# A change to a kernel

A Trainium2 kernel in raw Bass. Each change is traced through the code before it is run; then its result is given, and at the end why.

## The inputs

From the reference program:

~~~python
kernel_name = 'mk_gnn_preln_d4_gnn_r8_15e052'
~~~

The reference program's inputs, by name, type and shape:

~~~text
x: float32 [6250, 128]
src: int32 [100000]
dst: int32 [100000]
L0_gnn_W_neigh: float32 [128, 128]
L0_gnn_b_neigh: float32 [128]
L0_gnn_W_edge: float32 [128, 256]
L0_gnn_b_edge: float32 [128]
L0_gnn_W_lin: float32 [128, 256]
L0_gnn_b_lin: float32 [128]
L1_gnn_Wq: float32 [2, 128, 128]
L1_gnn_bq: float32 [2, 128]
L1_gnn_Wk: float32 [2, 128, 128]
L1_gnn_bk: float32 [2, 128]
L1_gnn_Wv: float32 [2, 128, 128]
L1_gnn_bv: float32 [2, 128]
L1_gnn_Wo: float32 [2, 128, 128]
L1_gnn_bo: float32 [2, 128]
L1_gnn_Wpos: float32 [2, 128, 128]
L1_gnn_bpos: float32 [2, 128]
L1_gnn_Wdeg: float32 [2, 1, 128]
L1_gnn_bdeg: float32 [2, 128]
L1_gnn_ln1_g: float32 [2, 128]
L1_gnn_ln1_b: float32 [2, 128]
L1_gnn_ln2_g: float32 [2, 128]
L1_gnn_ln2_b: float32 [2, 128]
L1_gnn_W1: float32 [2, 128, 512]
L1_gnn_b1: float32 [2, 512]
L1_gnn_W2: float32 [2, 512, 128]
L1_gnn_b2: float32 [2, 128]
L2_gnn_weight: float32 [128, 128]
L2_gnn_bias: float32 [128]
L3_gnn_W1: float32 [128, 128]
L3_gnn_b1: float32 [128]
L3_gnn_W2: float32 [128, 64]
L3_gnn_b2: float32 [64]
L3_gnn_Wd: float32 [64, 128]
L3_gnn_bd: float32 [128]
~~~

## The kernel

This version passes the check below. Parts that the changes do not touch are left out, as marked.

~~~python
import concourse.bass as bass
# ... lines 2 to 7 stand in the diff
AX = mybir.AxisListType
P = 128
N, E, D = 6250, 100000, 128
HEADS, HD, FF, DZ = 8, 16, 512, 64
NT = -(-N // P)
LAST = N - (NT - 1) * P
TG = 7
NG = NT // TG
assert NG * TG == NT
# ... lines 17 to 36 stand in the diff
class Events(dict):
    pass
def wait(eng, s, what, value, slot=None):
    if isinstance(value, int) and value <= 0:
        return
    eng.wait_ge(s[what] if slot is None else s[what][slot], value + s.base[what])
def gated(eng, passed):
    eng.sem_inc(passed)
class Chain:
    def __init__(self, eng, sem, per, base=0):
        self.eng, self.sem, self.per, self.base = eng, sem, per, base
    def turn(self, g):
        self.start, self.k = g * self.per + self.base, 0
    def link(self, ins):
        self.k += 1
        ins.then_inc(self.sem, 1)
        self.eng.wait_ge(self.sem, self.start + self.k)
    def end(self):
        assert self.k == self.per, (self.base, self.k, self.per)
def build(nc, a, out, debug=None):
    with ExitStack() as ctx:
        def sb(name, shape, dt=F32):
            return ctx.enter_context(nc.sbuf_tensor(name, shape, dt))
        def sem(name):
            return ctx.enter_context(nc.semaphore(name))
# ... lines 62 to 68 stand in the diff
        ACC = sb("ACC", [P, NT * AW])
# ... lines 70 to 84 stand in the diff
        WF2 = sb("WF2", [P, FF // P, D])
        B1T = sb("B1T", [P, FF // P])
        BL1 = sb("BL1", [P, 10, D])
        BIAS = sb("BIAS", [P, 5, D])
        COLUMNS = sb("COLUMNS", [P, 6])
        NODE = sb("NODE", [P, 8, NT])
        OUTD, IND, DEGN, RO, RI, DI, TMPN, MASK = (NODE[:, i, :] for i in range(8))
        ST = sb("ST", [P, TG, 6])
        MV = sb("MV", [P, TG, 2])
        RSTD = sb("RSTD", [P, TG])
        SD = sb("SD", [P, TG])
        EPS = sb("EPS", [P, 1])
        CT = sb("CT", [P, 2, TG])
# ... lines 98 to 105 left out
        M = SCR[:, 5120:5120 + 2 * S4 * L1W].rearrange("p (r s w) -> p r s w", r=2, s=S4)
# ... lines 107 to 110 left out
        XN = tmp(0).rearrange("p (t d) -> p t d", t=TG)
        XP = tmp(1).rearrange("p (t d) -> p t d", t=TG)
# ... lines 113 to 116 left out
        XB = ACC[:, NT * L1W:NT * L1W + TG * D].rearrange("p (t d) -> p t d", t=TG)
        XG = ACC[:, NT * L1W + TG * D:NT * L1W + 2 * TG * D].rearrange("p (t d) -> p t d", t=TG)
# ... lines 119 to 143 stand in the diff
        def end_phase(eng, key):
            n = phase[key] = phase.get(key, 0) + 1
# ... lines 146 to 159 left out
        column = {n: COLUMNS[:, i:i + 1] for i, n in enumerate(L1COLUMNS + ["b31", "b32"])}
# ... lines 161 to 167 left out
            return s.unsqueeze(3).broadcast_to([P, s.shape[1], HEADS, HD])
        def heads(ap):
# ... lines 170 to 182 stand in the diff
        once = ("oh", "tr", "oht", "exp", "prod", "att", "ex", "msg", "agg")
        names = dict(oh="onehot_built", tr="onehot_transposed", oht="onehot_t_copied",
                     exp="rows_expanded", prod="products_ready", red="products_reduced", att="scores_ready",
                     ex="exp_ready", msg="messages_ready", agg="edges_summed", acc="sums_added")
        sems = {k: sem(v) for k, v in names.items()}
        sems["staged"] = [sem(f"indices_staged{u}") for u in range(4)]
        sems["gath"] = [sem(f"gathered{u}") for u in range(4)]
# ... lines 190 to 197 left out
        ps, base = {}, dict.fromkeys(list(sems), 0)
# ... lines 199 to 208 left out
        meaning = dict(mv="variance_ready", sd="deviation_ready", h="h_ready", t="transposed", tc="transposed_copied", mm="product_ready", hp="table_rows",
# ... lines 210 to 213 left out
                       at="aggregate_transposed", atc="aggregate_t_copied", o="projected", hid="hidden_ready",
# ... lines 215 to 231 left out
        deg_step, deg_sum, deg_tot = sem("deg_step"), sem("deg_sum"), sem("deg_tot")
        out_done = sem("out_done")
        dD_pre = [sem(f"bias_step{l}") for l in range(2)]
        root_in, root_out = sem("root_operand_ready"), sem("root_ready")
        ind_step = sem("indegree_step")
# ... lines 237 to 248 left out
        def step_tiles(eng, o, gi):
            _, tiles = nc.values_load_multi_w_load_instructions(
                TILE[o][0:1, bass.ds(gi * S4, S4)], engines=(eng.engine,), min_val=0, max_val=NT - 1,
                skip_runtime_bounds_check_because="a count of the NT buckets that start by the step, less one")
            return tiles
        TABLE = {"diff": (tab_h, D), "att0": (tab_kv, 2 * D), "att1": (tab_kv, 2 * D), "conv": (tab_h, D),
                 "gcn1": (tab_h, D), "gcn2": (tab_z, DZ)}
        @block.sync
# ... lines 257 to 272 stand in the diff
                with sp.Fori(0, NG) as g:
                    wait(sp, s, ready, g + 1)
                    sp.dma_start(view[:, bass.ds(g * TG, TG), :], src).then_inc(s["st"], 16)
                    wait(sp, s, "st", (g + 1) * 16)
                    sp.sem_inc(s["free"])
            def load_l1(l):
                for n in L1MATS:
                    sp.dma_start(l1mat[n], a[n][l]).then_inc(w_l1, 16)
                for n in L1ROWS:
                    v = a[n][l, 0] if n == "Wdeg" else a[n][l]
                    sp.dma_start(row[n], v.partition_broadcast(P)).then_inc(w_l1, 16)
                for n in L1COLUMNS:
                    sp.dma_start(column[n], a[n][l].rearrange("(k one) -> k one", one=1)).then_inc(w_l1, 16)
                sp.dma_start(WF1[:, :], a["W1"][l]).then_inc(w_l1, 16)
                sp.dma_start(WF2[:, :, :], a["W2"][l].rearrange("(c k) d -> k c d", k=P)).then_inc(w_l1, 16)
                sp.dma_start(B1T[:, :], a["b1t"][l]).then_inc(w_l1, 16)
# ... lines 289 to 300 stand in the diff
                    for u in range(4):
                        load(it, u, False)
# ... lines 303 to 323 stand in the diff
                end_phase(sp, "sp")
                if l == 0:
# ... lines 326 to 336 left out
            sp.dma_start(out[(NT - 1) * P:N, :], X[0:LAST, NT - 1, :]).then_inc(out_done, 16)
            sp.wait_ge(out_done, 32)
        @block.gpsimd
        def _(pool):
            n = [0]
            def step(ins):
                n[0] += 1
                ins.then_inc(const_step, 1)
                pool.wait_ge(const_step, n[0])
            nc.gpsimd.memset(IDENT[:, :], 0.0)
# ... lines 347 to 353 stand in the diff
                                allow_small_or_imprecise_dtypes=True))
            step(nc.gpsimd.iota(IOTAS, [[1, STEPS]], base=0, channel_multiplier=0,
                                allow_small_or_imprecise_dtypes=True))
            step(nc.gpsimd.affine_select(out=IDENT[:, :], in_=IDENT[:, :], compare_op=ALU.not_equal, fill=1.0,
                                         base=0, pattern=[[-1, P]], channel_multiplier=1))
            step(nc.gpsimd.affine_select(out=BEFORE, in_=BEFORE, compare_op=ALU.is_gt, fill=0.0,
                                         base=0, pattern=[[1, P]], channel_multiplier=-1))
            nc.gpsimd.affine_select(out=MASK, in_=MASK, compare_op=ALU.is_gt, fill=0.0,
                                    base=N, pattern=[[-P, NT]], channel_multiplier=-1).then_inc(const_ready, 1)
            pool.wait_ge(list_cleared, 32)
# ... lines 364 to 414 stand in the diff
                    gated(pool, passed)
                    for q in range(PB // S4):
                        if not (first and u == 0):
                            wait(pool, s, freed, b * (PB // S4) + (q - 3))
                            gated(pool, passed)
# ... lines 420 to 445 stand in the diff
                end_phase(pool, "pool")
            gathers("conv", 1)
# ... lines 448 to 450 left out
            gathers("gcn2", 1)
            end_phase(pool, "pool")
# ... lines 453 to 470 stand in the diff
                if sig is not None:
                    ins.then_inc(sig, 1)
            def products(dst, pairs, sig):
                for j in range(TG):
                    for k, (t, w) in enumerate(pairs):
                        ins = nc.tensor.matmul(dst[:, j, :], t(j), w, start=k == 0, stop=k == len(pairs) - 1)
                if sig is not None:
# ... lines 478 to 491 stand in the diff
                w = {"att": L1W, "diff": D}.get(kind, TABLE[name][1])
                G = Gn
                def transpose(it, u):
                    gi = it * 4 + u
                    wait(pe, s, "oh", gi + 1)
                    wait(pe, s, "oht", gi - 1)
                    for j in range(S4):
                        ins = nc.tensor.transpose(R[0][:, (u % 2) * 512 + j * P:(u % 2) * 512 + (j + 1) * P],
                                                  OH[:, u % 4, j, :], IDENT[:, :])
                    ins.then_inc(s["tr"], 1)
                def expand(it, u):
                    gi = it * 4 + u
                    tiles = step_tiles(pe, o, gi)
                    wait(pe, s, "oht", gi + 1)
                    wait(pe, s, "att", gi - 1)
                    for j in range(S4):
                        ins = nc.tensor.matmul(R[1][:, (u % 2) * 512 + j * P:(u % 2) * 512 + (j + 1) * P],
                                               OHT[:, u % 2, j, :], Qf[:, bass.ds(tiles[j] * D, D)],
                                               start=True, stop=True)
                    ins.then_inc(s["exp"], 1)
                def summed(it, u):
# ... lines 513 to 519 left out
                    for j in range(S4):
                        oh = OH[:, u % 4, j, :]
                        at = j * 512 if kind == "diff" else u % 2 * 1024 + j * 256
                        dst = SUMS[:, at:at + w]
                        if kind == "att":
                            ins = nc.tensor.matmul(dst, oh, M[:, u % 2, j, :], start=True, stop=True)
                        else:
                            ins = nc.tensor.matmul(dst, oh, G[:, u, j, 0:w], start=True, stop=True)
                        if kind == "diff":
                            ins = nc.tensor.matmul(SUMS[:, at + D:at + AW], oh, M[:, u % 2, j, 0:D + 1],
# ... lines 530 to 698 left out
        def _(act):
# ... lines 700 to 705 left out
            def copied(dst, src, s, ready, done, g, k=P, how=ACT.Copy, **operands):
                wait(act, s, ready, g + 1)
                nc.scalar.activation(dst[0:k, :], src[0:k, 0:TG * D], how, **operands).then_inc(s[done], 1)
            def deviation(s, n):
                wait(act, s, "mv", n + 1)
                nc.scalar.activation(SD[:, :], MV[:, :, 1], ACT.Sqrt, bias=EPS[:, 0:1]).then_inc(s["sd"], 1)
# ... lines 712 to 717 stand in the diff
                copied(T1, R[0], dA, "t", "tc", g)
            end_phase(act, "act")
            def edge_pass(name):
                s, kind = ps[name], kind_of(name)
                def copy(it, u):
# ... lines 723 to 725 left out
                    nc.scalar.activation(OHT[:, u % 2, :, :].rearrange("p s w -> p (s w)"),
                                         R[0][:, (u % 2) * 512:(u % 2) * 512 + 512], ACT.Copy).then_inc(s["oht"], 1)
# ... lines 728 to 760 left out
            for l in range(2):
# ... lines 762 to 787 left out
                def gelu(g, *cs):
                    half = TG * P // 2
# ... lines 790 to 834 left out
        def _(dve):
            V = nc.vector
            def copied(dst, src):
# ... lines 838 to 927 stand in the diff
                    ins = V.bn_stats(ST[:, j, :], src(j))
                c.link(ins)
                gated(dve, passed)
                for j in range(TG):
                    ins = V.bn_aggr(MV[:, j, :], ST[:, j, :])
                ins.then_inc(s["mv"], 1)
                wait(dve, s, "sd", n + 1)
                c.link(V.reciprocal(RSTD[:, :], SD[:, :]))
                for j in range(TG):
                    ins = V.tensor_scalar(dst[:, j, :], src(j), MV[:, j, 0:1], RSTD[:, j:j + 1],
# ... lines 938 to 942 left out
            def turn_of(t, g):
                return t[:, bass.ds(g * TG, TG), :]
            def tile_in(t, g):
                return lambda j: t[:, bass.ds(g * TG + j, 1), :].rearrange("p t d -> p (t d)")
# ... lines 947 to 953 stand in the diff
                c.turn(g)
                layer_norm(c, dA, g, tile_in(X, g), XN)
                signal(V.tensor_scalar(XN[:, :, :], XN[:, :, :], 0.0, None, ALU.max), dA, "h", g)
                c.link(copied(turn_of(Y, g), XN[:, :, :]))
                wait(dve, dA, "mm", g + 1)
                wait(dve, dA, "free", g + 1)
# ... lines 960 to 971 stand in the diff
            def edge_pass(name, o):
                s, kind = ps[name], kind_of(name)
                w = {"att": L1W, "diff": AW}.get(kind, TABLE[name][1])
                G = Gw if kind == "att" else Gn
# ... lines 976 to 980 left out
                def add(it, u, tiles, j):
# ... lines 982 to 984 left out
                    wait(dve, s, "acc", gi * S4 + j)
                    at = j * 512 if kind == "diff" else u % 2 * 1024 + j * 256
                    dst = ACC[:, bass.ds(tiles[j] * w, w)]
                    V.tensor_tensor(dst, dst, SUMS[:, at:at + w], ALU.add).then_inc(s["acc"], 1)
                def body(it, u):
# ... lines 990 to 992 left out
                    tiles = None
                    if not (isinstance(gi, int) and gi == 0):
                        tiles = step_tiles(dve, o, before[0] * 4 + before[1])
                    def sums(*js):
# ... lines 997 to 1037 left out
                tiles = step_tiles(dve, o, GROUPS - 1)
# ... lines 1039 to 1079 left out
            for l in range(2):
# ... lines 1081 to 1096 left out
                def placed(g):
# ... lines 1098 to 1101 left out
                    for j in range(TG):
                        ins = V.scalar_tensor_tensor(XP[:, j, :], row["Wdeg"], CT[:, 0, j:j + 1], XP[:, j, :],
# ... lines 1104 to 1131 left out
                    projected(g)
                placed(NG - 1)
# ... lines 1134 to 1141 stand in the diff
                    c.turn(0)
                    c.link(V.tensor_copy(IND, accv[L1W][:, :, D + HEADS]))
# ... lines 1144 to 1290 left out
~~~

## The check

Each version is built for the chip and then run in the instruction-level simulator with its race detector on. The run must end, and the outputs must be finite and agree with the reference within bounds. A version can fail by a data race, a semaphore race, a deadlock, NaN or inf, wrong values, a read of memory that it has not written, or a refusal by the build. The simulator fills memory that was never written with NaN and refuses most reads of bytes that still belong to an earlier tile.

## Change 1, to the kernel above

~~~diff
--- before.py
+++ after.py
@@ -2,6 +2,8 @@
 from concourse import mybir
 from contextlib import ExitStack
 F32 = mybir.dt.float32
+F16 = mybir.dt.float16
+U16 = mybir.dt.uint16
 I32 = mybir.dt.int32
 ALU = mybir.AluOpType
 ACT = mybir.ActivationFunctionType
@@ -17,20 +19,21 @@
 SB = 28
 EC = -(-E // (P * 2 * SB)) * 2 * SB
 EFULL, EREST = E // EC, E % EC
-RB = 7
-assert NT % RB == 0
-PARTS = (0, 2, 7, EC // (2 * SB))
-EARLY = 14
 S4 = 4
 PB = 16
 STEPS = -(-((E - NT) // P + NT) // (2 * PB)) * 2 * PB
 GROUPS = STEPS // S4
 GTURNS = STEPS // PB // 4
-TURNS = [EC // (2 * SB), (EC - EARLY * (GTURNS - 1)) // (2 * SB)]
-assert TURNS[1] * 2 * SB + EARLY * (GTURNS - 1) == EC
+COLS = [EC, STEPS]
+SENT = [280, 280]
+RING = 8
+HALF = RING // 2
+assert all(n % (2 * SB) == 0 and (c - n) % RING == 0 for c, n in zip(COLS, SENT))
+VALID = 1 << 20
+LOW = 10
 AW = 2 * D + 1
 L1W = D + HEADS + 1
-OUT_OF_RANGE = 1 << 20
+UNPLACED = float(1 << 27)
 ENGINES = 5
 CHAIN = {"a": 5, "b": 10, "d0": 3, "e0": 4, "d1": 3, "e1": 4, "f": 4, "g": 0, "h": 0}
 TAIL = {"d0": 7, "e0": 2, "d1": 7, "e1": 6, "f": 1, "g": 1, "h": 1}
@@ -62,7 +65,7 @@
         tab_h = nc.dram_tensor("tab_h", (NT * P, D), F32, kind="Internal").ap()
         tab_kv = nc.dram_tensor("tab_kv", (NT * P, 2 * D), F32, kind="Internal").ap()
         tab_z = nc.dram_tensor("tab_z", (NT * P, DZ), F32, kind="Internal").ap()
-        lists = [nc.dram_tensor(f"list{o}", (P * STEPS, 2), I32, kind="Internal").ap() for o in range(2)]
+        lists = [nc.dram_tensor(f"list{o}", (P * STEPS, 1), I32, kind="Internal").ap() for o in range(2)]
         X = sb("X", [P, NT, D])
         Y = sb("Y", [P, NT, D])
         Q = sb("Q", [P, NT, D])
@@ -70,15 +73,15 @@
         accv = {w: ACC[:, 0:NT * w].rearrange("p (t w) -> p t w", w=w) for w in (AW, L1W, D, DZ)}
         LO = [sb(f"LO{o}", [P, STEPS]) for o in range(2)]
         TILE = [sb(f"TILE{o}", [1, STEPS], I32) for o in range(2)]
-        RECS = sb("RECS", [P, 3, EC], I32)
+        IDX = [sb(f"IDX{o}", [P, STEPS], I32) for o in range(2)]
         SCR = sb("SCR", [P, 7296])
         IOTA = sb("IOTA", [P, P])
         IDENT = sb("IDENT", [P, P])
         ONES = sb("ONES", [P, P])
         ZERO = sb("ZERO", [P, D])
-        STAGE = sb("STAGE", [P, 4, PB, 2], I32)
+        STAGE = sb("STAGE", [P, 4, PB], I32)
         SLOTS = sb("SLOTS", [P, 2, SB], I32)
-        PAIRS = sb("PAIRS", [P, 2, SB, 2], I32)
+        CODES = sb("CODES", [P, 2, SB], I32)
         WMAT = sb("WMAT", [P, 11, D])
         WL1 = sb("WL1", [P, 5, D])
         WF1 = sb("WF1", [P, FF])
@@ -119,25 +122,36 @@
         HS = tmp(5).rearrange("p (t d) -> p t d", t=TG)
         HS64 = tmp(5)[:, 0:TG * DZ].rearrange("p (t d) -> p t d", t=TG)
         Z64 = tmp(6)[:, 0:TG * DZ].rearrange("p (t d) -> p t d", t=TG)
-        LIST = SCR[:, 5376:5376 + 2 * STEPS].bitcast(I32).rearrange("p (s two) -> p s two", two=2)
-        col = [ACC[:, i * EC:(i + 1) * EC] for i in range(16)]
-        SRCI, DSTI = col[0].bitcast(I32), col[1].bitcast(I32)
-        HII, HI, RANK = col[2].bitcast(I32), col[3], col[6]
-        EQS, CUMS = (col[4], col[13]), (col[5], col[14])
-        SLOT, VAL, LOC = ([col[i].bitcast(I32), RECS[:, k, :]] for k, i in enumerate((7, 8, 9)))
-        POSA, POSB = col[13].bitcast(I32), col[14].bitcast(I32)
         Qf = Q[:, :, :].rearrange("p t d -> p (t d)")
-        GE, ONESC = ACC[:, 13 * EC:13 * EC + STEPS], col[15]
+        Yf = Y[:, :, :].rearrange("p t d -> p (t d)")
+        full = [ACC[:, i * STEPS:(i + 1) * STEPS] for i in range(15)]
+        SRCI, DSTI = full[0].bitcast(I32), full[1].bitcast(I32)
+        RANK, SPR, PPR, PAYA, PAYB, START128, VALS = full[2], full[3], full[4], full[5], full[6], full[7], full[8]
+        RANKI, LOWI, HIGHI, CODE, SLOT, LISTC = (full[i].bitcast(I32) for i in range(9, 15))
+        assert 15 * STEPS <= NT * AW
+        HW = STEPS // 2 + 32
+        half = [Yf[:, i * HW:(i + 1) * HW].bitcast(F16) for i in range(9)]
+        EQ, CUM, ONESC, TID, IOTAS16 = half[0:4], half[4:6], half[6], half[7], half[8]
+        OHS = Qf[:, 0:RING * STEPS // 2].bitcast(F16).rearrange("p (r s) -> p r s", r=RING)
+        OHP = Qf[:, RING * STEPS // 2:RING * STEPS // 2 + RING * P].bitcast(F16)\
+            .rearrange("p (r k s) -> p r k s", r=RING, k=2)
+        GE = SCR[:, 5376:5376 + STEPS]
+        half_consts = SCR[:, 5376 + STEPS:5376 + STEPS + 4 * P].bitcast(F16).rearrange("p (k s) -> p k s", s=P)
+        BEFORE16, ONES16, IDENT16, IOTA16 = (half_consts[:, i, :] for i in range(4))
+        DIAG = [half_consts[:, 4 + i, :] for i in range(4)]
         small = tmp(3, 2)
         IOTAS = small[:, 0:STEPS]
         BEFORE = small[:, STEPS:STEPS + P]
         STARTP = small[:, STEPS + P:STEPS + 2 * P]
-        CNT, NST, INCL, STARTS, BASE, NSTI, STARTT = (
-            small[:, STEPS + 2 * P + i * 64:STEPS + 2 * P + i * 64 + NT] for i in range(7))
+        NST, INCL, STARTS, NSTI, STARTT = (
+            small[:, STEPS + 2 * P + i * 64:STEPS + 2 * P + i * 64 + NT] for i in range(5))
         NSTI, STARTT = NSTI.bitcast(I32), STARTT[:, 0:1]
         R = [ctx.enter_context(nc.psum_tensor(f"R{i}", [P, 1024], F32)) for i in range(2)]
         SUMS = ctx.enter_context(nc.psum_tensor("SUMS", [P, 2048], F32))
         R += [SUMS[:, 0:1024], SUMS[:, 1024:2048]]
+        TOT, STARTR = SUMS[:, 1024:1024 + NT], SUMS[:, 1536:1536 + P]
+        def halves(ap, n):
+            return ap.rearrange("p (k n) -> p k n", k=2)[:, :, 0:n // 2]
         Rt = [r[:, 0:TG * D].rearrange("p (t d) -> p t d", t=TG) for r in R]
         phase_done, dense_done, passed = sem("phase_done"), sem("dense_done"), sem("passed")
         phase = {}
@@ -170,13 +184,14 @@
             return ap.rearrange("p t (h d) -> p t h d", h=HEADS)
         edges_in, x_in, w_in, w_l1, x_pad = sem("edges_in"), sem("x_in"), sem("w_in"), sem("w_l1"), sem("x_pad")
         const_ready, const_step = sem("const_ready"), sem("const_step")
-        early_staged, early_sent = sem("early_staged"), sem("early_scattered")
-        taken = sem("node_numbers_taken")
-        ids_cleared, list_cleared, clear_ready = sem("ids_cleared"), sem("list_cleared"), sem("clear_ready")
-        sort = [dict(step=sem(f"rank_step{o}"), counted=sem(f"bucket_counted{o}"), misc=sem(f"sort_step{o}"),
-                     counts=sem(f"counts_ready{o}"), sums=sem(f"bucket_sums{o}"), startp=sem(f"starts_ready{o}"),
+        list_cleared, clear_ready = sem("list_cleared"), sem("clear_ready")
+        ids_cleared, halves_ready = sem("ids_cleared"), sem("half_constants_ready")
+        sort = [dict(equal=sem(f"bucket_marked{o}"), scanned=sem(f"bucket_scanned{o}"), ranked=sem(f"bucket_ranked{o}"),
+                     picked=sem(f"ranks_picked{o}"), misc=sem(f"sort_step{o}"), startp=sem(f"starts_ready{o}"),
                      startt=sem(f"starts_transposed{o}"), ge=sem(f"reached_ready{o}"), tiles=sem(f"tiles_summed{o}"),
-                     slots=sem(f"slots_ready{o}"), staged=sem(f"scatter_staged{o}"),
+                     marked=sem(f"bucket_marked_again{o}"), diag=sem(f"start_diagonal{o}"), started=sem(f"starts_spread{o}"),
+                     slots=sem(f"slots_ready{o}"), staged=sem(f"scatter_staged{o}"), built=sem(f"one_hots_built{o}"),
+                     permuted=sem(f"columns_permuted{o}"),
                      sent=[sem(f"scattered{o}_{u}") for u in range(2)], listed=sem(f"list_loaded{o}"))
                 for o in range(2)]
         PASSES = ["diff", "att0", "att1", "conv", "gcn1", "gcn2"]
@@ -257,16 +272,20 @@
         def _(sp):
             sp.wait_ge(ids_cleared, 1)
             for ids, dst in ((a["src"], SRCI), (a["dst"], DSTI)):
-                sp.dma_start(dst[0:EFULL, :], ids[0:EFULL * EC].rearrange("(p c) -> p c", c=EC)).then_inc(edges_in, 16)
+                for first, last in ((0, 112), (112, EFULL)):
+                    sp.dma_start(dst[first:last, 0:EC], ids[first * EC:last * EC].rearrange("(p c) -> p c", c=EC))\
+                        .then_inc(edges_in, 16)
                 sp.dma_start(dst[EFULL:EFULL + 1, 0:EREST],
                              ids[EFULL * EC:E].rearrange("(p c) -> p c", c=EREST)).then_inc(edges_in, 16)
             sp.wait_ge(clear_ready, 1)
             for o in range(2):
-                sp.dma_start(lists[o].rearrange("(p s) two -> p s two", s=STEPS), LIST).then_inc(list_cleared, 16)
+                sp.dma_start(lists[o].rearrange("(p s) one -> p (s one)", s=STEPS), LISTC).then_inc(list_cleared, 16)
             sp.wait_ge(x_pad, 1)
             sp.dma_start(X[:, 0:NT - 1, :], a["x"][0:(NT - 1) * P, :].rearrange("(t p) d -> p t d", p=P))\
                 .then_inc(x_in, 16)
-            sp.dma_start(X[0:LAST, NT - 1, :], a["x"][(NT - 1) * P:N, :]).then_inc(x_in, 16)
+            for first, last in ((0, LAST // 16 * 16), (LAST // 16 * 16, LAST)):
+                sp.dma_start(X[first:last, NT - 1, :], a["x"][(NT - 1) * P + first:(NT - 1) * P + last, :])\
+                    .then_inc(x_in, 16)
             def store(table, src, s, ready):
                 view = table.rearrange("(t p) d -> p t d", p=P)
                 sp.sem_inc(s["free"])
@@ -289,12 +308,11 @@
             def stage_indices(name, o):
                 s = ps[name]
                 freed = "msg" if kind_of(name) == "att" else "agg"
-                entries = lists[o].rearrange("(p s) two -> p s two", s=STEPS)
                 def load(it, u, first):
                     b = it * 4 + u
                     if not first:
                         wait(sp, s, freed, b * (PB // S4) - 3 * (PB // S4))
-                    sp.dma_start(STAGE[:, u, :, :], entries[:, bass.ds(b * PB, PB), :]).then_inc(s["staged"][u], 16)
+                    sp.dma_start(STAGE[:, u, :], IDX[o][:, bass.ds(b * PB, PB)]).then_inc(s["staged"][u], 16)
                 for u in range(4):
                     load(0, u, True)
                 with sp.Fori(1, GTURNS) as it:
@@ -303,21 +321,21 @@
                 end_phase(sp, "sp")
             def load_list(o):
                 for u in range(2):
-                    sp.wait_ge(sort[o]["sent"][u], 16 * SB * TURNS[o])
-                if o == 1:
-                    sp.wait_ge(early_sent, 16 * EARLY * (GTURNS - 1))
-                sp.dma_start(LIST, lists[o].rearrange("(p s) two -> p s two", s=STEPS)).then_inc(sort[o]["listed"], 16)
+                    sp.wait_ge(sort[o]["sent"][u], 16 * SENT[o] // 2)
+                sp.dma_start(LISTC, lists[o].rearrange("(p s) one -> p (s one)", s=STEPS))\
+                    .then_inc(sort[o]["listed"], 16)
             load_l1(0)
+            sp.wait_ge(list_cleared, 32)
+            load_list(0)
+            sp.wait_ge(sort[1]["slots"], 1)
+            load_list(1)
             store(tab_h, HS[:, :, :], dA, "hp")
-            load_list(0)
             end_phase(sp, "sp")
             stage_indices("diff", 0)
             end_dense(sp)
             for l in range(2):
                 store(tab_kv, KV[:, :, :], dD[l], "kv")
                 end_phase(sp, "sp")
-                if l == 0:
-                    load_list(1)
                 stage_indices(f"att{l}", 1)
                 if l == 1:
                     store(tab_h, XP[:, :, :], dE[l], "hs")
@@ -347,7 +365,6 @@
             nc.gpsimd.memset(ONES[:, :], 1.0)
             nc.gpsimd.memset(ZERO[:, :], 0.0)
             nc.gpsimd.memset(EPS[:, :], 1e-5)
-            nc.gpsimd.memset(ONESC, 1.0)
             nc.gpsimd.memset(MASK, 1.0)
             step(nc.gpsimd.memset(BEFORE, 1.0))
             step(nc.gpsimd.iota(IOTA[:, :], [[1, P]], base=0, channel_multiplier=0,
@@ -364,51 +381,34 @@
             def scatters(o):
                 s = sort[o]
                 pool.wait_ge(s["slots"], 1)
-                def scatter(b, it, u, first):
+                def scatter(it, u, first):
+                    b = it * 2 + u
                     if not first:
                         pool.wait_ge(s["sent"][u], it * (16 * SB))
                         gated(pool, passed)
                     elif o == 1:
-                        if u == 0:
-                            pool.wait_ge(early_sent, 16 * EARLY * (GTURNS - 1))
-                        pool.wait_ge(sort[0]["sent"][u], 16 * SB * TURNS[0])
-                    nc.gpsimd.tensor_copy(PAIRS[:, u, :, 0], VAL[o][:, bass.ds(b * SB, SB)])
-                    nc.gpsimd.tensor_copy(PAIRS[:, u, :, 1], LOC[o][:, bass.ds(b * SB, SB)])
-                    nc.gpsimd.tensor_copy(SLOTS[:, u, :], SLOT[o][:, bass.ds(b * SB, SB)]).then_inc(s["staged"], 1)
+                        pool.wait_ge(sort[0]["sent"][u], 16 * SENT[0] // 2)
+                    nc.gpsimd.tensor_copy(CODES[:, u, :], CODE[:, bass.ds(b * SB, SB)])
+                    nc.gpsimd.tensor_copy(SLOTS[:, u, :], SLOT[:, bass.ds(b * SB, SB)]).then_inc(s["staged"], 1)
                     pool.wait_ge(s["staged"], b + 1)
                     gated(pool, passed)
                     for j in range(SB):
                         nc.gpsimd.indirect_dma_start(
-                            lists[o], bass.IndirectOffsetOnAxis(SLOTS[:, u, j:j + 1], 0), PAIRS[:, u, j, :], None,
+                            lists[o], bass.IndirectOffsetOnAxis(SLOTS[:, u, j:j + 1], 0), CODES[:, u, j:j + 1], None,
                             bounds_check=P * STEPS - 1, oob_is_err=False).then_inc(s["sent"][u], 16)
                 for u in range(2):
-                    scatter(u, 0, u, True)
-                for part, (first, last) in enumerate(zip(PARTS[:-1], PARTS[1:])):
-                    first, last = max(first, 1), min(last, TURNS[o])
-                    pool.wait_ge(s["slots"], part + 1)
-                    with pool.Fori(first, last) as it:
-                        for u in range(2):
-                            scatter(it * 2 + u, it, u, False)
+                    scatter(0, u, True)
+                with pool.Fori(1, SENT[o] // (2 * SB)) as it:
+                    for u in range(2):
+                        scatter(it, u, False)
             scatters(0)
+            scatters(1)
             end_phase(pool, "pool")
             def gathers(name, o):
                 s, kind = ps[name], kind_of(name)
                 table, w = TABLE[name]
                 freed = "msg" if kind == "att" else "agg"
                 G = Gw if kind == "att" else Gn
-                def stage_early(it):
-                    first = it * EARLY - EARLY + TURNS[1] * 2 * SB
-                    for k in range(2):
-                        nc.gpsimd.tensor_copy(PAIRS[:, 0, 0:EARLY, k], RECS[:, k + 1, bass.ds(first, EARLY)])
-                    nc.gpsimd.tensor_copy(SLOTS[:, 0, 0:EARLY], RECS[:, 0, bass.ds(first, EARLY)])\
-                        .then_inc(early_staged, 1)
-                    pool.wait_ge(early_staged, it)
-                    gated(pool, passed)
-                def scatter_early(u):
-                    for j in range(EARLY * u // 3, EARLY * (u + 1) // 3):
-                        nc.gpsimd.indirect_dma_start(
-                            lists[1], bass.IndirectOffsetOnAxis(SLOTS[:, 0, j:j + 1], 0), PAIRS[:, 0, j, :], None,
-                            bounds_check=P * STEPS - 1, oob_is_err=False).then_inc(early_sent, 16)
                 def block_of(it, u, first):
                     b = it * 4 + u
                     wait(pool, s, "staged", (it + 1) * 16, u)
@@ -420,26 +420,15 @@
                         for j in range(S4):
                             nc.gpsimd.indirect_dma_start(
                                 G[:, q, j, 0:w], None, table,
-                                bass.IndirectOffsetOnAxis(STAGE[:, u, q * S4 + j, 0:1], 0))\
+                                bass.IndirectOffsetOnAxis(STAGE[:, u, q * S4 + j:q * S4 + j + 1], 0))\
                                 .then_inc(s["gath"][q], 16)
                 for u in range(4):
                     block_of(0, u, True)
-                if kind == "diff":
-                    pool.wait_ge(sort[0]["sent"][0], 16 * SB * TURNS[0])
-                    gated(pool, passed)
                 with pool.Fori(1, GTURNS) as it:
-                    if kind == "diff":
-                        stage_early(it)
                     for u in range(4):
                         block_of(it, u, False)
-                        if kind == "diff" and u < 3:
-                            scatter_early(u)
-                    if kind == "diff":
-                        pool.wait_ge(early_sent, it * (16 * EARLY))
-                        gated(pool, passed)
                 end_phase(pool, "pool")
             gathers("diff", 0)
-            scatters(1)
             for l in range(2):
                 end_phase(pool, "pool")
                 gathers(f"att{l}", 1)
@@ -453,18 +442,60 @@
         @block.tensor
         def _(pe):
             pe.wait_ge(const_ready, 1)
-            def bucket_sums(o):
-                s = sort[o]
-                pe.wait_ge(s["counts"], 1)
-                nc.tensor.matmul(R[0][:, 0:NT], BEFORE, CNT, start=True, stop=True)
-                nc.tensor.matmul(R[0][:, 512:512 + NT], ONES[:, :], CNT, start=True, stop=True).then_inc(s["sums"], 1)
+            def rank(o):
+                s, c = sort[o], COLS[o]
+                h = c // 2
+                for t in range(NT):
+                    w, eq, cum = R[t % 2], EQ[t % 4], CUM[t % 2]
+                    pe.wait_ge(s["equal"], t + 1)
+                    if t >= 2:
+                        pe.wait_ge(s["picked"], t - 1)
+                    for k in range(2):
+                        nc.tensor.matmul(w[:, k * 512:k * 512 + h], BEFORE16, eq[:, k * h:(k + 1) * h],
+                                         start=True, stop=False)
+                    pe.wait_ge(s["scanned"], t + 1)
+                    for k in range(2):
+                        nc.tensor.matmul(w[:, k * 512:k * 512 + h], ONES16, cum[:, k * h:(k + 1) * h],
+                                         start=False, stop=True)
+                    nc.tensor.matmul(TOT[:, t:t + 1], ONES16, cum[:, c:c + 1], start=True, stop=True)\
+                        .then_inc(s["ranked"], 1)
                 pe.wait_ge(s["startp"], 1)
-                nc.tensor.transpose(R[1][:, 0:P], STARTP, IDENT[:, :]).then_inc(s["startt"], 1)
+                nc.tensor.transpose(STARTR, STARTP, IDENT[:, :]).then_inc(s["startt"], 1)
                 pe.wait_ge(s["ge"], 1)
-                h = STEPS // 2
-                nc.tensor.matmul(R[2][:, 0:h], ONES[:, :], GE[:, 0:h], start=True, stop=True)
-                nc.tensor.matmul(R[2][:, 512:512 + h], ONES[:, :], GE[:, h:STEPS], start=True, stop=True)\
-                    .then_inc(s["tiles"], 1)
+                pe.wait_ge(s["picked"], NT)
+                n = STEPS // 2
+                for k in range(2):
+                    ins = nc.tensor.matmul(R[0][:, k * 512:k * 512 + n], ONES[:, :], GE[:, k * n:(k + 1) * n],
+                                           start=True, stop=True)
+                ins.then_inc(s["tiles"], 1)
+                for t in range(NT):
+                    pe.wait_ge(s["marked"], t + 1)
+                    pe.wait_ge(s["diag"], t + 1)
+                    for k in range(2):
+                        ins = nc.tensor.matmul(SUMS[:, k * 512:k * 512 + h], DIAG[t % 4], EQ[t % 4][:, k * h:(k + 1) * h],
+                                               start=t == 0, stop=t == NT - 1)
+                    ins.then_inc(s["started"], 1)
+            def permute(o):
+                s, n = sort[o], (COLS[o] - SENT[o]) // RING
+                w = STEPS // 2
+                def column(it, u, first, last):
+                    if u % HALF == 0:
+                        pe.wait_ge(s["built"], it * 2 + (u // HALF + 1))
+                    for k in range(2):
+                        for q in range(2):
+                            at = k * 1024 + q * 512
+                            ins = nc.tensor.matmul(SUMS[:, at:at + w], OHP[:, u, k, :], OHS[:, u, q * w:(q + 1) * w],
+                                                   start=first and u == 0, stop=last and u == RING - 1)
+                    if u % HALF == HALF - 1:
+                        ins.then_inc(s["permuted"], 1)
+                pe.wait_ge(s["slots"], 1)
+                for u in range(RING):
+                    column(0, u, True, False)
+                with pe.Fori(1, n - 1) as it:
+                    for u in range(RING):
+                        column(it, u, False, False)
+                for u in range(RING):
+                    column(n - 1, u, False, True)
             def transposes(dst, src, sig, w=D):
                 for j in range(TG):
                     ins = nc.tensor.transpose(dst[0:w, j * P:(j + 1) * P], src(j), IDENT[:, :])
@@ -478,14 +509,16 @@
                     ins.then_inc(sig, 1)
             def tile_of(t, k=P):
                 return lambda j: t[0:k, j * P:(j + 1) * P]
-            bucket_sums(0)
+            pe.wait_ge(halves_ready, 1)
+            for o in range(2):
+                rank(o)
+                permute(o)
             pe.wait_ge(w_in, 16 * LOADS)
             with pe.Fori(0, NG) as g:
                 wait(pe, dA, "h", g + 1)
                 transposes(R[0], lambda j: XN[:, j, :], dA["t"])
                 wait(pe, dA, "tc", g + 1)
                 products(Rt[1], [(tile_of(T1), mat["Wn"])], dA["mm"])
-            bucket_sums(1)
             end_phase(pe, "pe")
             def edge_pass(name, o):
                 s, kind = ps[name], kind_of(name)
@@ -712,6 +745,15 @@
             for n in ("b31", "b32"):
                 v = a[n]
                 act.dma_start(column[n][0:v.shape[0]], v.rearrange("(k one) -> k one", one=1)).then_inc(w_in, 16)
+            def diagonals(o):
+                s = sort[o]
+                act.wait_ge(s["startp"], 1)
+                for t in range(NT):
+                    if t >= 4:
+                        act.wait_ge(s["started"], t - 3)
+                    nc.scalar.activation(DIAG[t % 4], IDENT16, ACT.Copy, scale=STARTS[:, t:t + 1]).then_inc(s["diag"], 1)
+            for o in range(2):
+                diagonals(o)
             act.wait_ge(w_in, 16 * LOADS)
             with act.Fori(0, NG) as g:
                 deviation(dA, g)
@@ -838,90 +880,135 @@
                 return V.tensor_scalar(dst, src, 0.0, None, ALU.add)
             V.memset(SRCI, NT * P)
             V.memset(DSTI, NT * P).then_inc(ids_cleared, 1)
-            V.memset(LIST[:, :, 0], 0)
-            V.memset(LIST[:, :, 1], -1).then_inc(clear_ready, 1)
+            V.memset(LISTC, 0).then_inc(clear_ready, 1)
             V.memset(X[:, NT - 1, :], 0.0).then_inc(x_pad, 1)
+            V.memset(ONESC, 1.0)
+            V.memset(ONES16, 1.0)
+            for cum in CUM:
+                V.memset(cum[:, 0:1], 0.0)
             dve.wait_ge(const_ready, 1)
-            dve.wait_ge(edges_in, 64)
-            def bucket(o, key, val):
-                s = sort[o]
-                m = Chain(dve, s["misc"], 100)
+            V.tensor_copy(BEFORE16, BEFORE)
+            V.tensor_copy(IDENT16, IDENT[:, :])
+            V.tensor_copy(IOTA16, IOTA[:, :])
+            V.tensor_copy(IOTAS16[:, 0:STEPS], IOTAS).then_inc(halves_ready, 1)
+            dve.wait_ge(halves_ready, 1)
+            dve.wait_ge(edges_in, 96)
+            chain = [Chain(dve, sort[o]["misc"], 100) for o in range(2)]
+            for m in chain:
                 m.turn(0)
-                V.tensor_copy(VAL[o], val)
-                V.tensor_single_scalar(LOC[o], key, P - 1, ALU.bitwise_and)
-                m.link(V.tensor_single_scalar(HII, key, P.bit_length() - 1, ALU.logical_shift_right))
-                V.tensor_copy(HI, HII)
-                m.link(V.memset(RANK, 0.0))
-                with dve.Fori(0, NT // RB) as it:
-                    for k in range(RB):
-                        if k >= 2:
-                            dve.wait_ge(s["counted"], it * RB + (k - 1))
-                        h = bass.ds(it * RB + k, 1)
-                        V.tensor_scalar(EQS[k % 2], HI, IOTA[:, h], 0.0, ALU.is_equal, ALU.add,
-                                        accum_out=CNT[:, h]).then_inc(s["counted"], 1)
-                    dve.wait_ge(s["counted"], it * RB + RB)
-                V.memset(STARTP, 1e9).then_inc(s["counts"], 1)
-                dve.wait_ge(s["sums"], 1)
-                m.link(V.tensor_scalar(NSTI, R[0][:, 512:512 + NT], float(P - 1), None, ALU.add))
+            def rank(o):
+                s, c, m = sort[o], COLS[o], chain[o]
+                h = c // 2
+                def equal(t, what):
+                    V.tensor_scalar(EQ[t % 4][:, 0:c], TID[:, 0:c], float(t), None, ALU.is_equal).then_inc(s[what], 1)
+                def pick(t):
+                    dve.wait_ge(s["ranked"], t + 1)
+                    if t:
+                        dve.wait_ge(s["picked"], t)
+                    V.copy_predicated(RANK[:, 0:c].rearrange("p (k n) -> p k n", k=2),
+                                      EQ[t % 4][:, 0:c].bitcast(U16).rearrange("p (k n) -> p k n", k=2),
+                                      halves(R[t % 2], c)).then_inc(s["picked"], 1)
+                m.link(V.memset(RANK, UNPLACED))
+                equal(0, "equal")
+                for t in range(NT):
+                    if t + 1 < NT:
+                        if t >= 3:
+                            dve.wait_ge(s["picked"], t - 2)
+                        equal(t + 1, "equal")
+                    dve.wait_ge(s["equal"], t + 1)
+                    V.tensor_tensor_scan(CUM[t % 2][:, 1:c + 1], ONESC[:, 0:c], EQ[t % 4][:, 0:c], 0.0, ALU.mult, ALU.add)\
+                        .then_inc(s["scanned"], 1)
+                    if t >= 1:
+                        pick(t - 1)
+                V.memset(STARTP, 1e9)
+                dve.wait_ge(s["ranked"], NT)
+                m.link(V.tensor_scalar(NSTI, TOT, float(P - 1), None, ALU.add))
+                pick(NT - 1)
                 m.link(V.tensor_single_scalar(NSTI, NSTI, P.bit_length() - 1, ALU.logical_shift_right))
                 m.link(V.tensor_copy(NST, NSTI))
                 m.link(V.tensor_tensor_scan(INCL, ONESC[:, 0:NT], NST, 0.0, ALU.mult, ALU.add))
                 m.link(V.tensor_tensor(STARTS, INCL, NST, ALU.subtract))
                 V.tensor_copy(STARTP[:, 0:NT], STARTS).then_inc(s["startp"], 1)
-                m.link(V.scalar_tensor_tensor(BASE, STARTS, float(P), R[0][:, 0:NT], ALU.mult, ALU.add))
+                dve.wait_ge(s["picked"], NT)
+                for t in range(2):
+                    equal(t, "marked")
+                m.link(V.tensor_copy(RANKI[:, 0:c], RANK[:, 0:c]))
                 dve.wait_ge(s["startt"], 1)
-                m.link(V.tensor_copy(STARTT, R[1][:, 0:1]))
+                m.link(V.tensor_copy(STARTT, STARTR[:, 0:1]))
                 V.tensor_scalar(GE, IOTAS, STARTT, None, ALU.is_ge).then_inc(s["ge"], 1)
+                V.tensor_single_scalar(LOWI[:, 0:c], RANKI[:, 0:c], P - 1, ALU.bitwise_and)
+                m.link(V.tensor_single_scalar(HIGHI[:, 0:c], RANKI[:, 0:c], P.bit_length() - 1, ALU.logical_shift_right))
+                m.link(V.tensor_copy(PPR[:, 0:c], LOWI[:, 0:c]))
+                for t in range(2, NT):
+                    if t >= 4:
+                        dve.wait_ge(s["started"], t - 3)
+                    equal(t, "marked")
                 dve.wait_ge(s["tiles"], 1)
-                half = STEPS // 2
-                for k in range(2):
-                    m.link(V.tensor_scalar(TILE[o][0:1, k * half:(k + 1) * half], R[2][0:1, k * 512:k * 512 + half],
-                                           -1.0, None, ALU.add))
-                done = 0
-                for part in range(len(PARTS) - 1):
-                    cols = slice(PARTS[part] * 2 * SB, PARTS[part + 1] * 2 * SB)
-                    carries = part < len(PARTS) - 2
-                    steps = []
-                    for k in range(RB + 1):
-                        if k < RB:
-                            steps += ([("equal", k)] if k == 0 else []) + [("count", k)]
-                        if k >= 1:
-                            steps += [("add", k - 1)]
-                        if k + 1 < RB:
-                            steps += [("equal", k + 1)]
-                        if k < RB:
-                            steps += ([("carry", k)] if carries else []) + [("pick", k)]
-                    needs = dict(equal=None, count="equal", carry="count", pick="carry" if carries else "count", add="pick")
-                    if part:
-                        dve.wait_ge(s["step"], done)
-                    with dve.Fori(0, NT // RB) as it:
-                        start = it * len(steps) + done
-                        for what, k in steps:
-                            h, eq, cum = bass.ds(it * RB + k, 1), EQS[k % 2][:, cols], CUMS[k % 2][:, cols]
-                            if needs[what]:
-                                dve.wait_ge(s["step"], start + steps.index((needs[what], k)) + 1)
-                            if what == "equal":
-                                ins = V.tensor_scalar(eq, HI[:, cols], IOTA[:, h], None, ALU.is_equal)
-                            elif what == "count":
-                                ins = V.tensor_tensor_scan(cum, ONESC[:, cols], eq, BASE[:, h], ALU.mult, ALU.add)
-                            elif what == "carry":
-                                ins = copied(BASE[:, h], CUMS[k % 2][:, cols.stop - 1:cols.stop])
-                            elif what == "pick":
-                                ins = V.tensor_tensor(cum, eq, cum, ALU.mult)
-                            else:
-                                ins = V.tensor_tensor(RANK[:, cols], RANK[:, cols], cum, ALU.add)
-                            ins.then_inc(s["step"], 1)
-                    done += len(steps) * (NT // RB)
-                    dve.wait_ge(s["step"], done)
-                    eq, cum, low, high = (v[:, cols] for v in (EQS[0], CUMS[0], POSA, POSB))
-                    m.link(V.tensor_scalar(HII[:, cols], RANK[:, cols], -1.0, None, ALU.add))
-                    V.tensor_single_scalar(low, HII[:, cols], P - 1, ALU.bitwise_and)
-                    m.link(V.tensor_single_scalar(high, HII[:, cols], P.bit_length() - 1, ALU.arith_shift_right))
-                    m.link(V.tensor_scalar(eq, HI[:, cols], float(NT), float(OUT_OF_RANGE), ALU.is_equal, ALU.mult))
-                    m.link(V.scalar_tensor_tensor(cum, low, float(STEPS), high, ALU.mult, ALU.add))
-                    V.tensor_tensor(SLOT[o][:, cols], cum, eq, ALU.add).then_inc(s["slots"], 1)
-                    dve.wait_ge(s["slots"], part + 1)
-            bucket(0, SRCI, DSTI)
+                n = STEPS // 2
+                m.link(V.tensor_scalar(TILE[o][0:1, :].rearrange("p (k n) -> p k n", k=2), halves(R[0][0:1, :], STEPS),
+                                       -1.0, None, ALU.add))
+                if o == 0:
+                    m.link(V.tensor_scalar(START128.rearrange("p (k n) -> p k n", k=2), halves(R[0], STEPS),
+                                           -1.0, float(P), ALU.add, ALU.mult))
+                dve.wait_ge(s["started"], NT)
+                m.link(V.tensor_tensor(SPR[:, 0:c].rearrange("p (k n) -> p k n", k=2),
+                                       HIGHI[:, 0:c].rearrange("p (k n) -> p k n", k=2), halves(SUMS[:, 0:1024], c), ALU.add))
+                V.scalar_tensor_tensor(SLOT[:, 0:SENT[o]], PPR[:, 0:SENT[o]], float(STEPS), SPR[:, 0:SENT[o]],
+                                       ALU.mult, ALU.add).then_inc(s["slots"], 1)
+                dve.wait_ge(s["slots"], 1)
+            def payload(o, key, value):
+                m, c = chain[o], COLS[o]
+                m.link(V.tensor_single_scalar(LOWI[:, 0:c], key, P - 1, ALU.bitwise_and))
+                m.link(V.scalar_tensor_tensor(CODE[:, 0:c], LOWI[:, 0:c], float(1 << 13), value, ALU.mult, ALU.add))
+                m.link(V.tensor_scalar(CODE[:, 0:c], CODE[:, 0:c], float(VALID), None, ALU.add))
+                V.tensor_single_scalar(LOWI[:, 0:c], CODE[:, 0:c], (1 << LOW) - 1, ALU.bitwise_and)
+                m.link(V.tensor_single_scalar(HIGHI[:, 0:c], CODE[:, 0:c], LOW, ALU.logical_shift_right))
+                V.tensor_copy(PAYA[:, 0:c], LOWI[:, 0:c])
+                m.link(V.tensor_copy(PAYB[:, 0:c], HIGHI[:, 0:c]))
+            def build_columns(o):
+                s, n = sort[o], (COLS[o] - SENT[o]) // RING
+                def column(it, u, first):
+                    at = bass.ds(it * RING + (SENT[o] + u), 1)
+                    if not first and u % HALF == 0:
+                        dve.wait_ge(s["permuted"], it * 2 + (u // HALF - 1))
+                    V.tensor_scalar(OHS[:, u, :], IOTAS16[:, 0:STEPS], SPR[:, at], None, ALU.is_equal)
+                    for k, pay in enumerate((PAYA, PAYB)):
+                        ins = V.tensor_scalar(OHP[:, u, k, :], IOTA16, PPR[:, at], pay[:, at], ALU.is_equal, ALU.mult)
+                    if u % HALF == HALF - 1:
+                        ins.then_inc(s["built"], 1)
+                for u in range(RING):
+                    column(0, u, True)
+                with dve.Fori(1, n) as it:
+                    for u in range(RING):
+                        column(it, u, False)
+            def merge(o):
+                s, m = sort[o], chain[o]
+                dve.wait_ge(s["permuted"], 2 * ((COLS[o] - SENT[o]) // RING))
+                codes = RANKI.rearrange("p (k n) -> p k n", k=2)
+                m.link(copied(RANK.rearrange("p (k n) -> p k n", k=2), halves(SUMS[:, 0:1024], STEPS)))
+                dve.wait_ge(s["listed"], 16)
+                m.link(V.tensor_tensor(RANK, RANK, LISTC, ALU.add))
+                m.link(V.scalar_tensor_tensor(codes, halves(SUMS[:, 1024:2048], STEPS), float(1 << LOW),
+                                              RANK.rearrange("p (k n) -> p k n", k=2), ALU.mult, ALU.add))
+                V.tensor_single_scalar(IDX[o][:, :], RANKI, (1 << 13) - 1, ALU.bitwise_and)
+                m.link(V.tensor_single_scalar(HIGHI, RANKI, 13, ALU.logical_shift_right))
+                m.link(V.tensor_scalar(LO[o][:, :], HIGHI, float(-P), None, ALU.add))
+            payload(0, SRCI[:, 0:EC], DSTI[:, 0:EC])
+            m = chain[0]
+            m.link(V.tensor_single_scalar(HIGHI[:, 0:EC], SRCI[:, 0:EC], P.bit_length() - 1, ALU.logical_shift_right))
+            m.link(V.tensor_copy(TID[:, 0:EC], HIGHI[:, 0:EC]))
+            rank(0)
+            build_columns(0)
+            merge(0)
+            m = chain[1]
+            m.link(V.tensor_tensor(VALS, START128, LO[0][:, :], ALU.add))
+            payload(1, IDX[0][:, :], VALS)
+            V.tensor_single_scalar(LOWI, RANKI, 20, ALU.logical_shift_right)
+            m.link(V.tensor_single_scalar(HIGHI, IDX[0][:, :], P.bit_length() - 1, ALU.logical_shift_right))
+            m.link(V.scalar_tensor_tensor(VALS, LOWI, -64.0, HIGHI, ALU.mult, ALU.add))
+            m.link(V.tensor_scalar(TID[:, 0:STEPS], VALS, 64.0, None, ALU.add))
+            rank(1)
+            build_columns(1)
             def layer_norm(c, s, n, src, dst, what=None, g=None):
                 gated(dve, passed)
                 for j in range(TG):
@@ -947,7 +1034,7 @@
             def signal(ins, s, what, g):
                 ins.then_inc(s[what], 1)
                 wait(dve, s, what, g + 1)
-            dve.wait_ge(x_in, 32)
+            dve.wait_ge(x_in, 48)
             dve.wait_ge(w_in, 16 * LOADS)
             c = Chain(dve, dA["steps"], CHAIN["a"], dA.base["steps"])
             with dve.Fori(0, NG) as g:
@@ -960,12 +1047,7 @@
                 signal(V.tensor_tensor(HS[:, :, :], Rt[1], over_tiles(bias["bn"]), ALU.add), dA, "hp", g)
                 c.link(copied(turn_of(Q, g), HS[:, :, :]))
                 c.end()
-            bucket(1, DSTI, SRCI)
-            def take_list(o):
-                dve.wait_ge(sort[o]["listed"], 16)
-                V.tensor_copy(LO[o][:, :], LIST[:, :, 1]).then_inc(taken, 1)
-                dve.wait_ge(taken, o + 1)
-            take_list(0)
+            merge(1)
             V.memset(ACC[:, :], 0.0)
             V.memset(OUTD, 0.0)
             end_phase(dve, "dve")
@@ -1134,8 +1216,6 @@
                 projected(NG - 2)
                 projected(NG - 1)
                 end_phase(dve, "dve")
-                if l == 0:
-                    take_list(1)
                 edge_pass(f"att{l}", 1)
                 if l == 0:
                     c = Chain(dve, ind_step, 5)
~~~

### Trace

1. Hunks in order.
- Constants: F16/U16, COLS, SENT, RING, VALID, LOW, UNPLACED; PARTS, EARLY and TURNS go.
- Memory: lists become one column; RECS goes, IDX is added, STAGE shrinks, PAIRS becomes CODES.
- Views: `full` over ACC; fp16 `half` over Y; OHS/OHP over Q; GE and fp16 constants over SCR; TOT/STARTR in SUMS.
- Semaphores: 19 per sort, `halves_ready`; early and `taken` ones go.
- SP: split edge and X loads, lists loaded earlier, indices staged from IDX.
- Pool: scatters of only 280 columns, both sorts before the first phase end; early scatters go.
- PE: `rank`, `permute`. ACT: `diagonals`. DVE: `rank`, `payload`, `build_columns`, `merge`; `take_list` goes.

2. Sizes. EC = 14*56 = 784, EFULL = 127, EREST = 432. STEPS: 780 + 49 = 829, rounded to 832; GTURNS = 13. COLS = [784, 832]; 784-280 = 504 = 63*8 and 832-280 = 552 = 69*8, 280 = 5*56, so the assertion holds. ACC: 15*832 = 12480 of 49*257 = 12593. Y: HW = 448 words, 896 halves, and CUM needs 833; nine take 4032 of 6272. Q: 3328 + 1024 = 4352 of 6272. SCR: GE ends at 6208, the constants at 6720 of 7296. SBUF shrinks: RECS frees 9408 bytes and IDX takes 6656. The semaphore total cannot be formed; the net growth is about 8.

3. Input counts. Three DMAs for each of two id arrays give 96, as `edges_in, 96` asks. LAST = 106 gives pieces 0..96 and 96..106, so X has three DMAs and `x_in, 48` matches. Only columns 0:EC of SRCI/DSTI are read, after a full memset to 6272.

4. Rank ring on DVE and PE. At t=0: equal 0 and 1, scan 0, no pick. At t=1: equal 2, scan 1, `pick(0)`. At t=3, `equal(4)` overwrites EQ[0] after `picked >= 1`, and pick 0 came after `ranked >= 1`, so PE and DVE readers of EQ[0] are finished. In general `equal(t+1)` replaces slot t-3 after `picked >= t-2`. CUM[t%2] is rewritten at t after `pick(t-2)` waited for `ranked >= t-1`. PE rewrites R[t%2] after `picked >= t-1`, which is pick t-2. At t=48 PE needs picked 47, supplied by `pick(46)` in trip 47; no cycle. While DVE reads one R, PE writes the other and TOT in SUMS, all different banks.

5. Does an accumulation flag destroy a group? In rank each half has its own bank, with start=True then start=False. TOT uses start=True on one column at a time; the Trainium skill's PSUM page says the flag clears bits, not data, so earlier TOT columns stay. The start-spreading matmuls open each of two SUMS banks at t=0 and close at 48. `permute` opens each of four banks once at u=0 of the first trip. Closed.

6. Rank values. BEFORE16 counts lower partitions in the column, CUM is exclusive because column 0 is zero and the scan starts at 1, and ONES16 sums it over partitions. Counts of at most 832 are exact in fp16, and the sum is fp32. `copy_predicated` takes an fp16 1.0 as nonzero U16 bits, with data from one PSUM operand. Padded ids give TID 49, match nothing and keep 2^27; HIGHI is 2^20, so their SPR equals no entry of IOTAS16.

7. Second marking and ACT. `equal(t,"marked")` for t>=4 waits `started >= t-3`, the last reader of its slot. DIAG uses the same bound. STARTS is linked before `startp`, and ACT waits on that. Can sort 1 overwrite STARTS or DIAG under ACT or PE? DVE waited `started` 49 in sort 0, which needs all 49 diagonals. DIAG values up to 832 are exact.

8. GE tiles go to R[0] after `picked` 49; DVE reads them into TILE and START128 with links. STARTR sits in another bank. SPR reads SUMS only after `started` 49, and PE enters permute only after `slots`, which follows that linked read. No bank collision remains.

9. Codes. `LOWI*8192 + value + 2^20` stays below 2^21, exact in fp32. PAYA <= 1023, PAYB <= 2046: exact in fp16. Each output cell receives at most one nonzero product. Merge gives low + list + 1024*high; cleared list words contribute 0. IDX takes 13 bits (6249 fits); LO is local for valid slots and -128 for empty ones, matching no lane of IOTA. Empty slots gather row 0, which is written.

10. Second sort: VALS = 128*tile + LO[0], the source id. RANKI>>20 is 1 or 0, so TID is dst>>7 or 64. START128 is written only for o=0 and survives until used. RANKI is not touched by `payload`. Intermediate writes to LOWI without a link are followed by a linked instruction before their reader.

11. One-hot ring. Trip 1 at u=0 waits permuted 1, at u=4 waits 2; PE waits built 3 and 4. The totals are 126 and 138, which `merge` waits for. Sort 1 overwrites trip-0 slots only after `merge(0)` waited 126. Pointer scalars SPR, PPR and PAY are all fp32 and were linked; two pointer scalars share a dtype as the VectorE page requires.

12. Scatters. Each u makes 5*28 = 140 DMAs, 2240 counts, equal to `16 * SENT[o] // 2`. SLOTS and CODES are reused after `it*448`. For sort 1 Pool waits 2240 on the old semaphores. CODE and SLOT have one copy now: DVE rewrites CODE in `payload(1)` after `merge(0)` waited `listed`, itself after all sends. LISTC is reloaded only after sort 1's `slots`, after merge 0 read it; the clearing DMA is over through `list_cleared`.

13. Does moving `load_list(1)` before `store` deadlock? DVE's phase needs `free` from SP, which now waits for slots and sends of sort 1. DVE raises slots in `rank(1)`, before that phase, and Pool sends without needing the phase. No cycle.

14. Phase A against the aliases. Y is rewritten while PE may still run `permute(1)`, but permute reads Q only; EQ and CUM readers are done through `started` and `ranked`. Q is rewritten only after `mm` g+1, and PE issues those products after permute; the TensorE page says matmuls complete in program order. PE then uses R[0], R[1], so SUMS keeps the codes until `merge(1)`. ACC is cleared after the merge. IDX[1] is finished before `end_phase`.

15. Builder risk. `halves(R[t % 2], c)` calls rearrange on a tensor, a form Bass shows. `bitcast(F16)` halves the element size on unit-step slices. The scan writes fp16 from fp16 inputs; whether the builder objects to that accumulation the Trainium skill does not say. No rule against it appears.

16. Weighing: no race, cycle or wrong value was found. The riskiest new access is DVE's write of Q in phase A over OHS/OHP, closed by `wait(dve, dA, "mm", g + 1)`. The forecast is a pass; the remaining doubt is a build refusal of the fp16 scan or predicated copy.

Verdict before the run: it passes the check (chance of passing: 74 in 100).

### Result

The version passed the check. It also gave the right result on a Trainium2 chip.

## Why change 1 passed

A near version failed with a data race:

~~~text
RaceCondition: Single-core race (core 0)
READ(ACC) without proper synchronization with prior op WRITE(ACC) which is DVE instruction #1748, but this READ is only synchronized with DVE instructions through #1747.
Prior Instruction I-11270 : DVE TensorScalarPtr wait:S[columns_permuted0]>=126 out=[dt.float32@ACC_set+1664:[[12593, 128], [1, 832]]] in=[dt.float32@SUMS_set:[[2048, 128], [512, 2], [1, 416]], 0] op0=AluOpType.add reverse0=False op1=AluOpType.bypass reverse1=False apply_transpose=False is_tensor_scalar_addr=False is_scalar_tensor_tensor=False is_tensor_tensor_scan=False negate_second_output=False 
[cut]
~~~

From that version to this one:

~~~diff
--- before.py
+++ after.py
@@ -986,5 +986,5 @@
                 dve.wait_ge(s["permuted"], 2 * ((COLS[o] - SENT[o]) // RING))
                 codes = RANKI.rearrange("p (k n) -> p k n", k=2)
-                copied(RANK.rearrange("p (k n) -> p k n", k=2), halves(SUMS[:, 0:1024], STEPS))
+                m.link(copied(RANK.rearrange("p (k n) -> p k n", k=2), halves(SUMS[:, 0:1024], STEPS)))
                 dve.wait_ge(s["listed"], 16)
                 m.link(V.tensor_tensor(RANK, RANK, LISTC, ALU.add))
~~~

The easiest place to break is `merge`. `RANK` is `full[2]`, words 1664 to 2495 of ACC. It takes the low codes from PSUM, and a few lines later `V.tensor_tensor(RANK, RANK, LISTC, ALU.add)` reads it on the same engine. `dve.wait_ge(s["listed"], 16)` lies between, but an SP DMA that does not wait for the DVE copy raises that semaphore, so it says nothing about the DVE copy. `m.link(copied(...))` makes the copy increment `misc` and DVE wait for it.

The near version dropped only that link. Its message names the copy: a write at `ACC_set+1664`, 832 words, from two 416-word halves of SUMS, waiting for `columns_permuted0` at 126. The reader is cut off; likely it is the add with LISTC, synchronized only through #1747 where the write is #1748.

The deciding rule is in the message and on the Trainium skill's VectorE page: a same-engine read after a write needs a wait or an explicit drain, because the automatic DRAIN after each VectorE op does not make it safe. Elsewhere in `merge` an unlinked instruction is followed by a linked one before its reader, which covers both. The near version on a chip: not run.

The trace in hindsight. The forecast was right. Steps 4, 8, 11 and 12 carried it: the ring waits, the bank separation, the totals 126 and 138, and 140 DMAs giving 2240 all recount. Step 9 passed through `merge` for values only and never set down whether the copy into RANK is ordered with the add that reads it; that is the line the near version broke, so the real risk was covered only by the general finding of no race. Step 10 tested that kind of link for LOWI alone. Steps 15 and 16 left the fp16 scan, and step 16 the predicated copy, as a doubt; the result settles that the build accepts both, and the chip run gave right values.

To carry over. When a change adds a chain of VectorE steps over one buffer, check each write that the next step reads for a wait on VectorE's own completion or an explicit drain; a wait between them on the semaphore of a DMA that was issued without waiting for that write does not order that pair.
